# A change to a kernel

A Trainium2 kernel in raw Bass. Each change is traced through the code before it is run; then its result is given, and at the end why.

## The inputs

From the reference program:

~~~python
kernel_name = 'mk_flamingo_gated_d1_seqx_r4_4c2f77'
~~~

The reference program's inputs, by name, type and shape:

~~~text
x: float32 [4, 1024, 256]
ctx_1024: float32 [4, 64, 256]
mask_BxSxS2_if1: int32 [4, 1024, 64]
g_xattn: float32 [1]
g_ffn: float32 [1]
L0_xattn_Wq: float32 [256, 256]
L0_xattn_bq: float32 [256]
L0_xattn_Wk: float32 [256, 256]
L0_xattn_bk: float32 [256]
L0_xattn_Wv: float32 [256, 256]
L0_xattn_bv: float32 [256]
L0_xattn_Wo: float32 [256, 256]
L0_xattn_bo: float32 [256]
L0_ffn_Wr: float32 [256, 8]
L0_ffn_br: float32 [8]
L0_ffn_W1: float32 [8, 256, 1024]
L0_ffn_W2: float32 [8, 1024, 256]
~~~

## The kernel

This version passes the check below. Parts that the changes do not touch are left out, as marked.

~~~python
import concourse.bass as bass
from concourse import mybir
from contextlib import ExitStack
B, S, H = 4, 1024, 256
SK = 64
NH, DK = 16, 16
E, F = 8, 1024
P = 128
HC = H // P
BLK, T = 512, 4
NBLK = B * S // BLK
NPAIR = NH // 2
BIG = float(2.0 ** 100)
TT = 256
# ... lines 15 to 19 left out
C_MEAN, C_RSTD, C_COEF, C_ID, ROW = H, H + 1, H + 2, H + 3, H + 4
# ... lines 21 to 26 left out
def wait(eng, sem, value, passed=None):
    if not isinstance(value, int) or value > 0:
        eng.wait_ge(sem, value)
        if passed is not None and not isinstance(value, int):
            eng.sem_inc(passed, 1)
# ... lines 32 to 54 left out
POOL_CONST, SETUP_DVE, NCONST = 24, 41, 16
class Chain:
    def __init__(self, eng, sem, per):
        self.eng, self.sem, self.per = eng, sem, per
    def begin(self, k):
        self.base, self.n = self.per * k, 0
    def add(self, ins):
        self.n += 1
        return ins.then_inc(self.sem, 1)
    def sync(self):
        self.eng.wait_ge(self.sem, self.base + self.n)
    def link(self, ins):
        self.add(ins)
        self.sync()
    def end(self):
        assert self.n == self.per, (self.n, self.per)
def build(nc, x, ctxT, mask, maskT, g_xattn, g_ffn, WqT, bq, WkT, bk, WvT, bv, WoT, bo, Wr, br, W1, W2, out):
# ... lines 72 to 81 left out
    with ctx:
        def sem(name):
            return ctx.enter_context(nc.semaphore(name))
        def sb(name, shape, dt, scope=ctx):
            return scope.enter_context(nc.sbuf_tensor(name, shape, dt))
        bank = {n: ctx.enter_context(nc.psum_tensor(n, [P, 512], f32))
                for n in ("X0", "X1", "S0", "S1", "T0", "T1", "O0", "O1")}
        X, SC, TS, O = ([bank[f"{n}{i}"] for i in range(2)] for n in "XSTO")
        identf = sb("identf", [P, P], f32)
# ... lines 91 to 95 left out
        A = ExitStack()
# ... lines 97 to 105 left out
        base = sb("base", [P, E], f32, A)
# ... lines 107 to 125 left out
        kT = sb("kT", [P, HC, B, SK], f32, A)
        kT_h = sb("kT_h", [P, HC, B, SK], f32r, A)
        kT_l = sb("kT_l", [P, HC, B, SK], f32r, A)
        kbd = sb("kbd", [P, B, HC, (NH // 2) * SK], f32r, A)
        kp_h = sb("kp_h", [P, HC, 2 * SK], f32r, A)
# ... lines 131 to 138 stand in the diff
        mb = [sb(f"mb{i}", [P, T, SK], bf16, A) for i in range(2)]
        mx = [sb(f"mx{i}", [SK + NH, BLK], f32r, A) for i in range(2)]
        st = sb("st", [P, T, 6], f32, A)
# ... lines 142 to 150 left out
        NPB = 4
        p_f = [sb(f"p_f{i}", [P, BLK], f32, A) for i in range(NPB)]
        p_h = [sb(f"p_h{i}", [P, BLK], f32r, A) for i in range(NPB)]
        p_l = [sb(f"p_l{i}", [P, BLK], f32r, A) for i in range(NPB)]
        den = sb("den", [P, BLK], f32, A)
        rden = sb("rden", [P, BLK], f32, A)
# ... lines 157 to 159 left out
        pay = [sb(f"pay{i}", [P, T, ROW], f32, A) for i in range(2)]
        st2 = sb("st2", [P, T, 6], f32, A)
        mv2 = sb("mv2", [P, T, 2], f32, A)
        ve2 = sb("ve2", [P, T], f32, A)
        xn2 = sb("xn2", [P, T, H], f32, A)
        xn2T = sb("xn2T", [P, HC, BLK], f32, A)
        ez = sb("ez", [E, BLK], f32, A)
        e1 = sb("e1", [P, T, E], f32, A)
# ... lines 168 to 173 left out
        rk = sb("rk", [P, T, E], f32, A)
# ... lines 175 to 189 left out
        et = sb("et", [P, NT], f32, A)
        cs = sb("cs", [P, NT], f32, A)
        row_f = sb("row_f", [P, 2, NT], f32, A)
# ... lines 193 to 202 stand in the diff
            "stats1", "stats2", "eps1", "eps2", "chain_ctx", "chain_route", "chain_slot", "chain_tab", "chain_tab2",
            "tab_ready", "osc0", "osc1", "pool_passed", "sp_passed", "dve_passed", "pe_passed",
            "w1_in0", "w1_in1", "w2_in0", "w2_in1", "g_in0", "g_in1",
# ... lines 206 to 211 left out
        rows_in = [s["rows_in0"], s["rows_in1"]]
        sel_f = cn[0:SK + NH].rearrange("p c n -> p (c n)").rearrange("p (j h k) -> p j h k", h=2, k=SK)
        ctx_t = xn2T[:].rearrange("p c (b d k) -> p c b d k", b=B, d=2)
# ... lines 215 to 220 stand in the diff
                def const(dst, src):
                    sp.dma_start(dst, src).then_inc(s["consts_in"], 16)
# ... lines 223 to 230 stand in the diff
                    sp.dma_start(pay[b.h][:, :, 0:H], x_v[b.k]).then_inc(rows_in[b.h], 16)
                def step(n, a, b, c, d):
                    if n is not None and not (isinstance(n.k, int) and n.k == 0):
# ... lines 234 to 251 left out
            def _(pool):
# ... lines 253 to 276 left out
                done(pool.affine_select(out=identf[:], in_=identf[:], compare_op=ALU.not_equal, fill=1.0,
                                        base=0, pattern=[[-1, P]], channel_multiplier=1))
                done(pool.affine_select(out=before_bf[:], in_=before_bf[:], compare_op=ALU.is_gt, fill=0.0,
                                        base=0, pattern=[[1, P]], channel_multiplier=-1))
                done(pool.affine_select(out=headmask[:], in_=headmask[:], compare_op=ALU.is_ge, fill=0.0,
                                        base=0, pattern=[[-DK, NH // 2]], channel_multiplier=1))
                done(pool.affine_select(out=sel_f[0:SK], in_=sel_f[0:SK], compare_op=ALU.not_equal, fill=1.0,
                                        base=0, pattern=[[0, NPAIR], [0, 2], [-1, SK]], channel_multiplier=1))
# ... lines 285 to 289 left out
                done(pool.affine_select(out=tri[:], in_=tri[:], compare_op=ALU.is_ge, fill=0.0,
                                        base=0, pattern=[[1, E], [-1, E]], channel_multiplier=0))
                sync()
                done(pool.affine_select(out=headmask[:], in_=headmask[:], compare_op=ALU.is_ge, fill=0.0,
                                        base=DK - 1, pattern=[[DK, NH // 2]], channel_multiplier=-1))
# ... lines 295 to 299 left out
                    pool.dma_start(bins[E * CAP + h * half:E * CAP + (h + 1) * half, :].rearrange("(n p) c -> p n c", p=P),
                                   padding[:].unsqueeze(1).broadcast_to([P, half // P, ROW])).then_inc(scat[h], 16)
                def token_masks(a):
# ... lines 303 to 313 stand in the diff
                                       bo_b[:].unsqueeze(1).broadcast_to([P, T, H]),
                                       ALU.add).then_inc(s["xb_done"], 1)
                def rstd(b, moments, eps_out, result, ready, done_, steps):
                    wait(pool, ready, T * (b.k + 1), s["pool_passed"])
                    pool.tensor_scalar(eps_out[:], moments[:, :, 1], EPS, None, ALU.add).then_inc(steps, 1)
                    wait(pool, steps, b.k + 1, s["pool_passed"])
                    pool.tensor_tensor(result, eps_out[:], half_exp[:], ALU.pow).then_inc(done_, 1)
                def keys(m):
                    wait(pool, s["tsc_done"], NPAIR * 2 * m, s["pool_passed"])
                    for src, dst in ((kT_h, kp_h), (kT_l, kp_l)):
                        for c in range(HC):
                            pool.tensor_tensor(
                                dst[:, c, :].rearrange("p (h k) -> p h k", h=2),
                                src[:, c, m, :].bitcast(f32).unsqueeze(1).broadcast_to([P, 2, SK]),
                                halfmask[:].unsqueeze(2).broadcast_to([P, 2, SK]), ALU.mult)\
                                .then_inc(s["k_ready"], 1)
                def scatter(b):
                    wait(pool, s["slot_ready"], b.k + 1, s["pool_passed"])
                    wait(pool, s["pay_ready"], 2 * (b.k + 1), s["pool_passed"])
                    wait(pool, s["rstd2_ready"], b.k + 1, s["pool_passed"])
                    for t in range(T):
# ... lines 335 to 371 stand in the diff
                run_blocks(pool, step)
                for h in range(2):
                    wait(pool, scat[h], 16 + 16 * T * NBLK // 2, s["pool_passed"])
            @blk.scalar
            def _(act):
                act.wait_ge(s["consts_in"], 16 * NCONST)
                act.activation(tgt[:], tg[:], ACT.Tanh).then_inc(s["setup_act"], 1)
                def xn_hi(a, c):
                    act.wait_ge(s["xT_done"], HC * a.k + c + 1)
                    wait(act, s["q_done"], HC * a.k)
                    act.copy(xnT_h[:, c, :], X[c][:]).then_inc(s["xnT_hi"], 1)
                def q_hi(a):
                    for c in range(HC):
                        act.wait_ge(s["q_done"], HC * a.k + c + 1)
                        wait(act, s["tsc_done"], NPAIR * (a.k - 1))
                        act.activation(q_h[a.h][:, c, :], X[c][:], ACT.Identity, bias=bq_c[:, c:c + 1])\
                           .then_inc(s["q_hi"], 1)
                def maxima(a):
                    act.wait_ge(s["mxT_done"], a.k + 1)
                    act.copy(mx[a.h][SK:SK + NH, :], SC[0][0:NH, :]).then_inc(s["mx_ready"], 1)
                def exps(b, g):
# ... lines 393 to 399 stand in the diff
                        act.wait_ge(s["exp_done"], n + 1)
                        wait(act, s["pv_done"], n - NPB + 1)
                        act.copy(p_h[j % NPB][:], p_f[j % NPB][:]).then_inc(s["p_hi"], 1)
                def sums(b, g):
                    act.wait_ge(s["pv_done"], NPAIR * b.k + 2 * g + 2)
                    v, r = 64 * (g % 2), 64 - 64 * (g % 2)
                    if g % 2 == 0:
                        wait(act, s["ctx_done"], 2 * b.k + g // 2)
                        wait(act, (s["ctx_lo0"], s["ctx_lo1"])[g // 2], b.k)
                    act.copy(den[v:v + 64, :], O[g % 2][r:r + 64, :]).then_inc(s["den_ready"], 1)
                    act.copy(cn[v:v + 64, g // 2, :], O[g % 2][v:v + 64, :]).then_inc(s["den_ready"], 1)
                def ctx_high(b, c):
                    act.wait_ge(s["ctx_done"], 2 * b.k + c + 1)
                    wait(act, s["wo_done"], T * b.k)
                    act.copy(c_h[:, c, :], cn[:, c, :]).then_inc(s["ctx_hi"], 1)
# ... lines 415 to 418 left out
                def route_exp(c):
                    act.wait_ge(s["lg_done"], c.k + 1)
                    wait(act, s["ezT_done"], c.k)
                    act.activation(ez[:], X[0][0:E, :], ACT.Exp, bias=nbr_c[:, 0:1], scale=-1.0)\
                       .then_inc(s["ez_ready"], 1)
# ... lines 424 to 437 stand in the diff
                        sums(b, 0)
                        exps(b, 2)
                        sums(b, 1)
                        exps(b, 3)
                    if c is not None:
                        xn2_copy(c)
# ... lines 444 to 455 stand in the diff
            def _(dve):
                su = Chain(dve, s["setup_dve"], SETUP_DVE)
                su.begin(0)
# ... lines 459 to 470 left out
                su.add(dve.memset(vbd_l[:].bitcast(f32), 0.0))
                su.add(dve.tensor_scalar(nbr_c[:], br_c[:], -1.0, None, ALU.mult))
                dve.wait_ge(s["setup_act"], 1)
                su.add(dve.tensor_scalar(wos, wo_t, tgt[:, 0:1], None, ALU.mult))
                su.sync()
# ... lines 476 to 486 stand in the diff
                    dve.wait_ge(s["setup_pe"], c + 1)
                    su.add(dve.tensor_scalar(kT[:, c], X[c][:, 0:B * SK].rearrange("p (b k) -> p b k", b=B),
                                             bk_c[:, c:c + 1], DK ** -0.5, ALU.add, ALU.mult))
                su.sync()
                su.link(dve.tensor_copy(kT_h[:], kT[:]))
# ... lines 492 to 505 left out
                su.link(dve.tensor_scalar(bo_b[:], O[0][:, 0:H], tgt[:, 0:1], None, ALU.mult))
                su.end()
                def place_values(m):
                    wait(dve, s["pv_done"], NPAIR * 2 * m)
# ... lines 510 to 522 stand in the diff
                    wait(dve, ch.sem, ch.base + ch.n, s["dve_passed"])
                    for t in range(T):
                        dve.bn_aggr(moments[:, t, :], stats[:, t, :]).then_inc(ready, 1)
                lnc = Chain(dve, s["stats1"], T)
                ln2c = Chain(dve, s["stats2"], T)
# ... lines 528 to 532 left out
                def norm1(n):
                    dve.wait_ge(s["rstd_ready"], n.k + 1)
                    wait(dve, s["xT_done"], HC * n.k)
                    for t in range(T):
                        dve.tensor_scalar(xn[:, t, :], xt[n.h][:, t, :], mv[:, t, 0:1], rs[:, t:t + 1],
                                          ALU.subtract, ALU.mult).then_inc(s["xn_ready"], 1)
                def xn_lo(a):
                    for c in range(HC):
                        dve.wait_ge(s["xnT_hi"], HC * a.k + c + 1)
                        dve.tensor_tensor(xnT_l[:, c, :], X[c][:], xnT_h[:, c, :].bitcast(f32), ALU.subtract)\
                           .then_inc(s["xnT_ready"], 1)
                def q_lo(a):
                    for c in range(HC):
                        dve.wait_ge(s["q_hi"], HC * a.k + c + 1)
                        dve.scalar_tensor_tensor(q_l[a.h][:, c, :], X[c][:], bq_c[:, c:c + 1],
                                                 q_h[a.h][:, c, :].bitcast(f32), ALU.add, ALU.subtract)\
                           .then_inc(s["q_ready"], 1)
                def maxes(a, t):
                    for c in range(HC):
                        n = HC * T * a.k + HC * t + c
                        dve.wait_ge(s["tok_scored"], n + 1)
                        if t == 0 and c == 0:
# ... lines 555 to 565 stand in the diff
                        cch.begin(b.k)
                    dve.wait_ge(s["den_ready"], 8 * b.k + 4 * c + 4)
                    cch.link(dve.reciprocal(rden[:], den[:]))
                    dve.tensor_tensor(cn[:, c, :], cn[:, c, :], rden[:], ALU.mult).then_inc(s["ctx_done"], 1)
                def ctx_low(c):
                    dve.wait_ge(s["ctx_hi"], HC * (c.k + 1))
                    dve.tensor_tensor(c_l[:, 1, :], cn[:, 1, :], c_h[:, 1, :].bitcast(f32), ALU.subtract)\
                       .then_inc(s["ctx_lo1"], 1)
                def residual(b):
                    for u in range(2):
                        dve.wait_ge(s["wo_done"], T * b.k + 2 * u + 2)
# ... lines 577 to 583 stand in the diff
                    dve.wait_ge(s["x1_done"], 2 * (c.k + 1))
                    norm_stats(c, pay[c.h], st2, mv2, s["stat2_ready"], ln2c)
                def norm2(c):
                    dve.wait_ge(s["rstd2_ready"], c.k + 1)
                    wait(dve, s["x2T_done"], HC * c.k)
                    for t in range(T):
                        dve.tensor_scalar(xn2[:, t, :], pay[c.h][:, t, 0:H], mv2[:, t, 0:1],
                                          pay[c.h][:, t, C_RSTD:C_RSTD + 1], ALU.subtract, ALU.mult)\
                           .then_inc(s["xn2_ready"], 1)
                    dve.tensor_copy(pay[c.h][:, :, C_MEAN], mv2[:, :, 0]).then_inc(s["pay_ready"], 1)
                rch = Chain(dve, s["chain_route"], 7)
# ... lines 595 to 601 stand in the diff
                    rch.link(dve.tensor_tensor(eq[:], pr[:], pm[:].unsqueeze(2).broadcast_to([P, T, E]), ALU.is_equal))
                    rch.link(dve.tensor_tensor(w_[:], eq[:], prio[:].unsqueeze(1).broadcast_to([P, T, E]), ALU.mult))
                    rch.link(dve.tensor_reduce(wm[:], w_[:], AX.X, ALU.max))
# ... lines 605 to 607 left out
                    dve.tensor_copy(pay[c.h][:, :, C_ID], tokid[:]).then_inc(s["pay_ready"], 1)
                    rch.link(dve.tensor_scalar(tokid[:], tokid[:], float(BLK), None, ALU.add))
                    rch.end()
                sch = Chain(dve, s["chain_slot"], 4)
# ... lines 612 to 620 stand in the diff
                    sch.end()
# ... lines 622 to 656 stand in the diff
                        norm1_stats(n)
                    if a is not None:
# ... lines 659 to 666 stand in the diff
                dve.wait_ge(s["chain_slot"], 4 * NBLK)
                tc.link(dve.tensor_tensor(cnt[:], base[:], ecap[:], ALU.subtract))
                tc.link(dve.tensor_tensor(over[:], cnt[:].unsqueeze(2).broadcast_to([P, E, MIN_TILES]),
# ... lines 670 to 690 left out
            def _(pe):
                pe.wait_ge(s["consts_in"], 16 * NCONST)
                pe.wait_ge(s["pool_const"], POOL_CONST)
                for oc in range(HC):
                    for c in range(HC):
                        mm = pe.matmul(X[oc][:, 0:B * SK], wk_t[:, c, oc * P:(oc + 1) * P],
                                       ctx_t[:, c, :, 0, :], start=(c == 0), stop=(c == HC - 1))
                    mm.then_inc(s["setup_pe"], 1)
                for b in range(B):
                    o = SC[b // 2][:, (b % 2) * H:(b % 2 + 1) * H]
                    pe.matmul(o, ones_row[:], bv_r[:], start=True, stop=False)
                    for c in range(HC):
                        mm = pe.matmul(o, ctx_t[:, c, b].rearrange("p d k -> p (d k)"), wv_t[:, c, :],
                                       start=False, stop=(c == HC - 1))
                    if b % 2:
                        mm.then_inc(s["setup_pe"], 1)
                pe.matmul(O[0][:, 0:H], ones_row[:], bo_r[:], start=True, stop=True).then_inc(s["setup_pe"], 1)
                pe.wait_ge(s["setup_dve"], SETUP_DVE)
                def product(o, terms):
                    for n, (l, r) in enumerate(terms):
                        mm = pe.matmul(o, l, r, start=(n == 0), stop=(n == len(terms) - 1))
                    return mm
                def turn_x(a, c):
                    if c == 0:
                        wait(pe, s["q_ready"], HC * a.k)
                        wait(pe, s["ez_ready"], a.k - 2)
                    for t in range(T):
                        if c == 0:
                            pe.wait_ge(s["xn_ready"], T * a.k + t + 1)
                        mm = pe.transpose(X[c][:, t * P:(t + 1) * P], xn[:, t, c * P:(c + 1) * P], identf[:])
                    mm.then_inc(s["xT_done"], 1)
                def queries(a):
                    pe.wait_ge(s["xnT_ready"], HC * (a.k + 1))
                    for oc in range(HC):
                        o = slice(oc * P, (oc + 1) * P)
                        product(X[oc][:], [(w[:, c, o], z[:, c, :]) for c in range(HC) for w, z in
                                           ((wq_h, xnT_h), (wq_l, xnT_h), (wq_h, xnT_l))])\
# ... lines 728 to 741 stand in the diff
                                  start=False, stop=True).then_inc(s["tok_scored"], 1)
                def turn_maxima(a):
                    pe.wait_ge(s["max_done"], HC * T * (a.k + 1))
                    for t in range(T):
                        mm = pe.transpose(SC[0][0:NH, t * P:(t + 1) * P], smax[:, t, :], identf[:])
                    mm.then_inc(s["mxT_done"], 1)
# ... lines 748 to 753 stand in the diff
                        wait(pe, s["exp_done"], NPAIR * b.k + j - 1)
                        pe.matmul(TS[j % 2][:], sel[:, j, :], mx[b.h][:], start=True, stop=False)
                    for n, (kk, qq) in enumerate(((kp_h, q_h), (kp_l, q_h), (kp_h, q_l))):
                        for j in (2 * g, 2 * g + 1):
                            r, c = slice(32 * (j % 4), 32 * (j % 4) + 32), j // 4
                            mm = pe.matmul(TS[j % 2][:], kk[r, c, :], qq[b.h][r, c, :], start=False, stop=(n == 2))
                            if n == 2:
                                mm.then_inc(s["tsc_done"], 1)
                def values(b, g):
# ... lines 763 to 784 stand in the diff
                    pe.wait_ge(s["q_ready"], HC * min(c.k + 3, NBLK) if isinstance(c.k, int) else HC * (c.k + 3))
                    for i in range(HC):
                        for t in range(T):
                            if i == 0:
                                pe.wait_ge(s["xn2_ready"], T * c.k + t + 1)
                            mm = pe.transpose(X[i][:, t * P:(t + 1) * P], xn2[:, t, i * P:(i + 1) * P], identf[:])
                        mm.then_inc(s["x2T_done"], 1)
                def logits(c):
                    pe.wait_ge(s["xn2T_ready"], HC * (c.k + 1))
                    for i in range(HC):
                        mm = pe.matmul(X[0][0:E, :], wr_sb[:, i, :], xn2T[:, i, :], start=(i == 0), stop=(i == HC - 1))
# ... lines 796 to 809 stand in the diff
                                  start=(t == 0), stop=False, skip_group_check=True)
                    mm = pe.matmul(o, before_bf[:], onehot[:], start=False, stop=True, skip_group_check=True)
                    mm.then_inc(s["rank_done"], 1)
# ... lines 813 to 857 stand in the diff
        xe = sb("xe", [P, 2, H], f32)
        xeT_h = sb("xeT_h", [P, HC, TT], f32r)
        xeT_l = sb("xeT_l", [P, HC, TT], f32r)
# ... lines 861 to 870 left out
        HB = [bank[n] for n in ("S0", "S1", "T0", "T1")]
        w1_in, w2_in, g_in, osc = ([s[f"{n}{i}"] for i in range(2)] for n in ("w1_in", "w2_in", "g_in", "osc"))
        with nc.Block() as blk:
            @blk.sync
            def _(sp):
                def expert(b):
                    return sp.value_load(tab[0:1, 1, bass.ds(b.k, 1)], min_val=0, max_val=E - 1)
                def load_w1(b):
                    wait(sp, s["w1_ready"], b.k - 1, s["sp_passed"])
                    sp.dma_start(w1_raw[b.h][:], W1_v[bass.ds(expert(b), 1)].rearrange("e p c n -> p (e c) n"))\
                      .then_inc(w1_in[b.h], 16)
                def load_tile(b):
                    wait(sp, s["w2_ready"], b.k - 1, s["sp_passed"])
                    sp.dma_start(w2_raw[b.h][:], W2_v[bass.ds(expert(b), 1)].rearrange("e p c n -> p (e c) n"))\
                      .then_inc(w2_in[b.h], 16)
                    if isinstance(b.k, int) and b.k == 0:
                        sp.wait_ge(s["pads_done"], 16 * E)
                    wait(sp, s["o_ready"], 2 * (b.k - 1), s["sp_passed"])
# ... lines 889 to 907 left out
            def _(pool):
                def store(b):
                    wait(pool, s["o_ready"], 2 * (b.k + 1), s["pool_passed"])
# ... lines 911 to 919 left out
                for h in range(2):
                    wait(pool, osc[h], 32 * ((NT + 1 - h) // 2), s["pool_passed"])
# ... lines 922 to 954 left out
            def _(dve):
# ... lines 956 to 963 left out
                def normalize(a):
# ... lines 965 to 967 left out
                    for t in range(2):
                        dve.tensor_scalar(xe[:, t, :], g[:, t, 0:H], g[:, t, C_MEAN:C_MEAN + 1],
                                          g[:, t, C_RSTD:C_RSTD + 1], ALU.subtract, ALU.mult).then_inc(s["xe_ready"], 1)
# ... lines 971 to 1005 left out
            def _(pe):
                def turn(a):
                    wait(pe, s["xeT_ready"], a.k)
                    for t in range(2):
                        pe.wait_ge(s["xe_ready"], 2 * a.k + t + 1)
                        for c in range(HC):
                            mm = pe.transpose(X[0][:, c * TT + t * P:c * TT + (t + 1) * P],
                                              xe[:, t, c * P:(c + 1) * P], identf[:])
                    mm.then_inc(s["xeT_done"], 1)
                def first_layer(a, u):
# ... lines 1016 to 1019 left out
                    for f in (2 * u, 2 * u + 1):
# ... lines 1021 to 1023 left out
                        for n, (l, r) in enumerate(terms):
                            mm = pe.matmul(HB[u][:, (f % 2) * TT:(f % 2 + 1) * TT], l, r,
                                           start=(n == 0), stop=(n == len(terms) - 1))
                    mm.then_inc(s["l1_done"], 1)
                def second_layer(b, t, chunks):
# ... lines 1029 to 1032 left out
                    for f in chunks:
                        if t == 0 and f % 2 == 0:
                            pe.wait_ge(s["h_ready"], NU * b.k + f // 2 + 1)
                        for n, (hh, ww) in enumerate(((h_h, w2_h), (h_h, w2_l), (h_l, w2_h))):
                            mm = pe.matmul(O[t][:, 0:H], hh[b.h][:, f, z], ww[b.h][:, f, :],
# ... lines 1038 to 1082 left out
~~~

## The check

Each version is built for the chip and then run in the instruction-level simulator with its race detector on. The run must end, and the outputs must be finite and agree with the reference within bounds. A version can fail by a data race, a semaphore race, a deadlock, NaN or inf, wrong values, a read of memory that it has not written, or a refusal by the build. The simulator fills memory that was never written with NaN and refuses most reads of bytes that still belong to an earlier tile. The race detector takes semaphore waits and drains, with what follows from them, as order. Queue order serves between TensorE's matmuls and transposes, except in the row-tile case below; on another engine it does not order a compute instruction's write after an earlier compute instruction's read, whatever the distance. It also counts as data races, when nothing orders them, two engines on one PSUM bank and 32-partition quadrant, reads included; two matmuls from different row tiles of one tiling mode into one bank and quadrant; and two Pool instructions in which different Q7 cores both read or both write the same 16 partitions, the cores being counted from each operand's start partition. A wait on an engine's compute instruction covers its earlier compute instructions. Most reads of SBUF or PSUM bytes last written under another tensor's name are refused, padding included.

## Change 1, to the kernel above

~~~diff
--- before.py
+++ after.py
@@ -131,8 +131,9 @@
         kp_l = sb("kp_l", [P, HC, 2 * SK], f32r, A)
         v_h = sb("v_h", [P, B, H], f32r, A)
         v_l = sb("v_l", [P, B, H], f32r, A)
-        vbd_h = sb("vbd_h", [P, NPAIR, P], f32r, A)
-        vbd_l = sb("vbd_l", [P, NPAIR, P], f32r, A)
+        VSTEP = P + 2 * DK
+        vbd_h = sb("vbd_h", [P, HC, 4, VSTEP], f32r, A)
+        vbd_l = sb("vbd_l", [P, HC, 4, VSTEP], f32r, A)
         xt = [sb(f"xt{i}", [P, T, H], f32, A) for i in range(2)]
         mi = [sb(f"mi{i}", [P, T, SK], i32, A) for i in range(2)]
         miT = [sb(f"miT{i}", [SK, BLK], i32, A) for i in range(2)]
@@ -193,10 +194,10 @@
         s = {n: sem(n) for n in (
             "consts_in", "x_in0", "x_in1", "m_in0", "m_in1",
             "pool_const", "setup_dve", "setup_act", "setup_pe",
-            "mask_ready", "xb_done", "rstd_ready", "rstd2_ready", "k_ready", "v_ready",
+            "tmask_ready", "kmask_ready", "xb_done", "rstd_ready", "rstd2_ready", "k_ready", "v_ready",
             "stat_ready", "xn_ready", "xT_done", "xnT_hi", "xnT_ready", "q_done", "pads_done", "rows_in0", "rows_in1", "den_ready", "ezT_done", "ez_used", "q_hi", "q_ready",
             "tok_scored", "max_done", "mxT_done", "mx_ready",
-            "tsc_done", "exp_done", "p_hi", "p_even", "p_odd", "pv_done", "ctx_done", "ctx_hi", "ctx_lo0", "ctx_lo1", "wo_done",
+            "tsc_done", "exp_done", "p_hi", "p_lo_pool", "p_lo_dve", "pv_done", "ctx_done", "ctx_hi", "ctx_lo0", "ctx_lo1", "wo_done",
             "x1_done",
             "stat2_ready", "xn2_ready", "x2T_done", "xn2T_ready", "lg_done", "ez_ready", "pay_ready",
             "onehot_ready", "rank_done", "slot_ready", "scat0", "scat1",
@@ -215,6 +216,11 @@
         wos, wv_t = xn[:, 0:HC, :], xn[:, HC:2 * HC, :]
         wk_t, wq_t = xn2[:, 0:HC, :], xn2[:, HC:2 * HC, :]
         wo_t = rden[:].rearrange("p (c n) -> p c n", c=HC)
+        def wait_p_low(eng, k, j):
+            if 4 <= j < 6:
+                wait(eng, s["p_lo_dve"], 2 * k + j - 3)
+            else:
+                wait(eng, s["p_lo_pool"], 6 * k + (j if j < 4 else j - 2) + 1)
         with nc.Block() as blk:
             @blk.sync
             def _(sp):
@@ -223,8 +229,9 @@
                 def load(n):
                     wait(sp, s["xn_ready"], T * (n.k - 1), s["sp_passed"])
                     sp.dma_start(xt[n.h][:], x_v[n.k]).then_inc(x_in[n.h], 16)
-                    wait(sp, s["mask_ready"], 2 * (n.k - 1), s["sp_passed"])
+                    wait(sp, s["tmask_ready"], n.k - 1, s["sp_passed"])
                     sp.dma_start(mi[n.h][:], mask_v[n.k]).then_inc(m_in[n.h], 16)
+                    wait(sp, s["kmask_ready"], n.k - 1, s["sp_passed"])
                     sp.dma_start(miT[n.h][:], maskT_v[n.m, n.h]).then_inc(m_in[n.h], 16)
                 def load_rows(b):
                     wait(sp, scat[b.h], 16 + 16 * T * b.m, s["sp_passed"])
@@ -303,11 +310,11 @@
                     wait(pool, m_in[a.h], 32 * (a.m + 1), s["pool_passed"])
                     wait(pool, s["tok_scored"], 2 * T * (a.k - 1), s["pool_passed"])
                     pool.tensor_scalar(mb[a.h][:], mi[a.h][:], 0.0, -BIG, ALU.is_equal, ALU.mult)\
-                        .then_inc(s["mask_ready"], 1)
+                        .then_inc(s["tmask_ready"], 1)
                 def key_masks(a):
                     wait(pool, s["tsc_done"], NPAIR * (a.k - 1), s["pool_passed"])
                     pool.tensor_scalar(mx[a.h][0:SK, :], miT[a.h][:], 0.0, -BIG, ALU.is_equal, ALU.mult)\
-                        .then_inc(s["mask_ready"], 1)
+                        .then_inc(s["kmask_ready"], 1)
                 def bias_rows(b):
                     wait(pool, rows_in[b.h], 16 * (b.m + 1), s["pool_passed"])
                     pool.tensor_tensor(pay[b.h][:, :, 0:H], pay[b.h][:, :, 0:H],
@@ -335,37 +342,36 @@
                         pool.indirect_dma_start(
                             out=bins, out_offset=bass.IndirectOffsetOnAxis(ap=slot[b.h][:, t:t + 1], axis=0),
                             in_=pay[b.h][:, t, :], in_offset=None).then_inc(scat[b.h], 16)
-                def split_odd(b, g):
-                    i = (2 * g + 1) % NPB
-                    wait(pool, s["p_hi"], NPAIR * b.k + 2 * g + 2, s["pool_passed"])
-                    pool.tensor_tensor(p_l[i][:], p_f[i][:], p_h[i][:].bitcast(f32), ALU.subtract)\
-                        .then_inc(s["p_odd"], 1)
+                def split(b, g):
+                    for j in (2 * g, 2 * g + 1):
+                        i = j % NPB
+                        wait(pool, s["p_hi"], NPAIR * b.k + j + 1, s["pool_passed"])
+                        pool.tensor_tensor(p_l[i][:], p_f[i][:], p_h[i][:].bitcast(f32), ALU.subtract)\
+                            .then_inc(s["p_lo_pool"], 1)
                 def ctx_low(b):
                     wait(pool, s["ctx_hi"], HC * b.k + 1, s["pool_passed"])
                     pool.tensor_tensor(c_l[:, 0, :], cn[:, 0, :], c_h[:, 0, :].bitcast(f32), ALU.subtract)\
                         .then_inc(s["ctx_lo0"], 1)
                 def step(n, a, b, c, d):
                     if b is not None:
-                        split_odd(b, 0)
+                        split(b, 0)
+                        split(b, 1)
                     if a is not None:
                         token_masks(a)
-                    if b is not None:
-                        split_odd(b, 1)
-                    if a is not None:
-                        key_masks(a)
+                    if c is not None:
+                        rstd(c, mv2, ve2, pay[c.h][:, :, C_RSTD], s["stat2_ready"], s["rstd2_ready"], s["eps2"])
                     if d is not None:
                         scatter(d)
-                    if c is not None:
-                        rstd(c, mv2, ve2, pay[c.h][:, :, C_RSTD], s["stat2_ready"], s["rstd2_ready"], s["eps2"])
-                    if b is not None:
-                        split_odd(b, 2)
-                        ctx_low(b)
+                    if b is not None:
+                        split(b, 3)
                     if n is not None:
                         rstd(n, mv, ve, rs[:], s["stat_ready"], s["rstd_ready"], s["eps1"])
                     if b is not None:
-                        split_odd(b, 3)
-                    if a is not None and a.h == 0:
-                        keys(a.m)
+                        ctx_low(b)
+                    if a is not None:
+                        key_masks(a)
+                        if a.h == 0:
+                            keys(a.m)
                     if b is not None:
                         bias_rows(b)
                 wait(pool, s["setup_dve"], SETUP_DVE, s["pool_passed"])
@@ -393,7 +399,10 @@
                     for j in (2 * g, 2 * g + 1):
                         n = NPAIR * b.k + j
                         act.wait_ge(s["tsc_done"], n + 1)
-                        wait(act, (s["p_even"], s["p_odd"])[j % 2], 4 * b.k + g - 1)
+                        if j >= NPB:
+                            wait_p_low(act, b.k, j - NPB)
+                        else:
+                            wait_p_low(act, b.k - 1, j - NPB + NPAIR)
                         act.activation(p_f[j % NPB][:], TS[j % 2][:], ACT.Exp).then_inc(s["exp_done"], 1)
                     for j in (2 * g, 2 * g + 1):
                         n = NPAIR * b.k + j
@@ -424,14 +433,12 @@
                 def step(n, a, b, c, d):
                     if a is not None:
                         xn_hi(a, 0)
+                        xn_hi(a, 1)
                     if b is not None:
                         exps(b, 0)
-                    if a is not None:
-                        xn_hi(a, 1)
+                        exps(b, 1)
                     if c is not None:
                         ctx_high(c, 1)
-                    if b is not None:
-                        exps(b, 1)
                     if a is not None:
                         q_hi(a)
                     if b is not None:
@@ -444,12 +451,12 @@
                     if b is not None:
                         ctx_high(b, 0)
                         sums(b, 2)
+                    if a is not None:
+                        maxima(a)
                     if c is not None:
                         route_exp(c)
                     if b is not None:
                         sums(b, 3)
-                    if a is not None:
-                        maxima(a)
                 act.wait_ge(s["setup_dve"], SETUP_DVE)
                 run_blocks(act, step)
             @blk.vector
@@ -476,11 +483,10 @@
                 su.add(dve.tensor_tensor(wq_l[:], wq_t, wq_h[:].bitcast(f32), ALU.subtract))
                 su.add(dve.tensor_copy(wo_h[:], wos))
                 for h2 in range(2):
-                    for j2 in range(2):
-                        for odd in range(2):
-                            o = SK * (1 - odd) + 32 * j2 + DK * h2
-                            su.add(dve.memset(vbd_h[h2 * SK:(h2 + 1) * SK].rearrange("p (g o j) c -> p g o j c", j=2, o=2)
-                                              [:, :, odd, j2, o:o + DK].bitcast(f32), 1.0))
+                    for i in range(4):
+                        o = P * i + (SK if i < 2 else 0) + 2 * DK * (i % 2) + DK * h2
+                        su.add(dve.memset(vbd_h[h2 * SK:(h2 + 1) * SK].rearrange("p c i n -> p c (i n)")
+                                          [:, :, o:o + DK].bitcast(f32), 1.0))
                 su.sync()
                 su.add(dve.tensor_tensor(wo_l[:], wos, wo_h[:].bitcast(f32), ALU.subtract))
                 for c in range(HC):
@@ -510,13 +516,10 @@
                     for src, dst in ((v_h, vbd_h), (v_l, vbd_l)):
                         for h2 in range(2):
                             r = slice(h2 * SK, (h2 + 1) * SK)
-                            for j2 in range(2):
-                                for odd in range(2):
-                                    o = SK * odd + 32 * j2 + DK * h2
-                                    dve.tensor_copy(
-                                        dst[r].rearrange("p (g o j) c -> p g o j c", j=2, o=2)[:, :, odd, j2, o:o + DK],
-                                        src[r, m, :].rearrange("p (g o j h d) -> p g o j h d", o=2, j=2, h=2, d=DK)
-                                        [:, :, odd, j2, h2, :]).then_inc(s["v_ready"], 1)
+                            dve.tensor_copy(
+                                dst[r, :, :, DK * h2:DK * h2 + DK],
+                                src[r, m, :].rearrange("p (c i h d) -> p c i h d", i=4, h=2, d=DK)[:, :, :, h2, :])\
+                                .then_inc(s["v_ready"], 1)
                 def norm_stats(b, src, stats, moments, ready, ch):
                     for t in range(T):
                         ch.add(dve.bn_stats(stats[:, t, :], src[:, t, 0:H]))
@@ -555,11 +558,12 @@
                             wait(dve, s["mxT_done"], a.k)
                         dve.tensor_reduce(smax[:, t, c * 8:c * 8 + 8], SC[c][:].rearrange("p (h k) -> p h k", k=SK),
                                           AX.X, ALU.max).then_inc(s["max_done"], 1)
-                def split_even(b, g):
-                    i = 2 * g % NPB
-                    dve.wait_ge(s["p_hi"], NPAIR * b.k + 2 * g + 1)
-                    dve.tensor_tensor(p_l[i][:], p_f[i][:], p_h[i][:].bitcast(f32), ALU.subtract)\
-                       .then_inc(s["p_even"], 1)
+                def split(b, g):
+                    for j in (2 * g, 2 * g + 1):
+                        i = j % NPB
+                        dve.wait_ge(s["p_hi"], NPAIR * b.k + j + 1)
+                        dve.tensor_tensor(p_l[i][:], p_f[i][:], p_h[i][:].bitcast(f32), ALU.subtract)\
+                           .then_inc(s["p_lo_dve"], 1)
                 cch = Chain(dve, s["chain_ctx"], HC)
                 def context(b, c):
                     if c == 0:
@@ -577,7 +581,7 @@
                         if u == 0:
                             dve.wait_ge(s["xb_done"], b.k + 1)
                         dve.tensor_tensor(pay[b.h][:, 2 * u:2 * u + 2, 0:H],
-                                          O[u][:].rearrange("p (t c) -> p t c", t=2),
+                                          SC[u][:].rearrange("p (t c) -> p t c", t=2),
                                           pay[b.h][:, 2 * u:2 * u + 2, 0:H], ALU.add).then_inc(s["x1_done"], 1)
                 def norm2_stats(c):
                     ln2c.begin(c.k)
@@ -595,7 +599,7 @@
                 def route(c):
                     rch.begin(c.k)
                     dve.wait_ge(s["ezT_done"], c.k + 1)
-                    rch.link(dve.tensor_scalar(e1[:], SC[1][:, 64:64 + T * E].rearrange("p (t e) -> p t e", e=E),
+                    rch.link(dve.tensor_scalar(e1[:], O[1][:, 64:64 + T * E].rearrange("p (t e) -> p t e", e=E),
                                                1.0, None, ALU.add))
                     rch.link(dve.reciprocal(pr[:], e1[:]))
                     rch.link(dve.tensor_reduce(pm[:], pr[:], AX.X, ALU.max))
@@ -612,9 +616,9 @@
                 def slots(c):
                     sch.begin(c.k)
                     dve.wait_ge(s["rank_done"], c.k + 1)
-                    sch.link(dve.tensor_tensor(rk[:], SC[1][:, 0:T * E].rearrange("p (t e) -> p t e", t=T),
+                    sch.link(dve.tensor_tensor(rk[:], O[1][:, 0:T * E].rearrange("p (t e) -> p t e", t=T),
                                                base[:].unsqueeze(1).broadcast_to([P, T, E]), ALU.add))
-                    sch.add(dve.tensor_tensor(base[:], base[:], SC[1][:, T * E:(T + 1) * E], ALU.add))
+                    sch.add(dve.tensor_tensor(base[:], base[:], O[1][:, T * E:(T + 1) * E], ALU.add))
                     sch.add(dve.tensor_tensor(rsel[:], rk[:], onehot[:, 0:T, :], ALU.mult))
                     sch.sync()
                     sch.link(dve.tensor_reduce(slot_f[:], rsel[:], AX.X, ALU.add))
@@ -622,35 +626,33 @@
                     dve.wait_ge(scat[c.h], 16 + 16 * T * c.m)
                     dve.tensor_copy(slot[c.h][:], slot_f[:]).then_inc(s["slot_ready"], 1)
                 def step(n, a, b, c, d):
+                    if a is not None:
+                        xn_lo(a)
+                    if c is not None:
+                        context(c, 1)
                     if b is not None and b.h == 0:
                         place_values(b.m)
-                    if a is not None:
-                        xn_lo(a)
                     if c is not None:
                         ctx_low(c)
-                    if b is not None:
-                        split_even(b, 0)
                     if d is not None:
                         route(d)
-                    if b is not None:
-                        split_even(b, 1)
+                    if a is not None:
+                        q_lo(a)
                     if c is not None:
                         residual(c)
                         norm2_stats(c)
                     if d is not None:
                         slots(d)
                     if a is not None:
-                        q_lo(a)
                         maxes(a, 0)
+                    if b is not None:
+                        split(b, 2)
                     if c is not None:
                         norm2(c)
-                    if b is not None:
-                        split_even(b, 2)
                     if a is not None:
                         maxes(a, 1)
                     if b is not None:
                         context(b, 0)
-                        split_even(b, 3)
                     if a is not None:
                         maxes(a, 2)
                     if n is not None:
@@ -659,8 +661,6 @@
                         maxes(a, 3)
                     if n is not None:
                         norm1(n)
-                    if b is not None:
-                        context(b, 1)
                 run_blocks(dve, step)
                 tc = Chain(dve, s["chain_tab"], 10)
                 tc.begin(0)
@@ -728,14 +728,14 @@
                             .then_inc(s["q_done"], 1)
                 def token_scores(a, t):
                     pe.wait_ge(s["q_hi"], HC * (a.k + 1))
-                    pe.wait_ge(s["mask_ready"], 2 * (a.k + 1))
+                    pe.wait_ge(s["tmask_ready"], a.k + 1)
                     for c in range(HC):
                         n = HC * T * a.k + HC * t + c
                         wait(pe, s["max_done"], n - 1)
                         if t == 0 and c == 0:
                             wait(pe, s["mx_ready"], a.k)
-                        if t == 0 and c == 1:
-                            wait(pe, s["slot_ready"], a.k - 2)
+                        if t == 0:
+                            wait(pe, s["x1_done"], 2 * (a.k - 2) + c + 1)
                         pe.matmul(SC[c][:], q_h[a.h][:, c, t * P:(t + 1) * P], kbd[:, a.m, c, :],
                                   start=True, stop=False)
                         pe.matmul(SC[c][:], ident_bf[:], mb[a.h][:, t, :].unsqueeze(1).broadcast_to([P, NH // 2, SK]),
@@ -748,6 +748,7 @@
                 def key_scores(b, g):
                     if g == 0:
                         pe.wait_ge(s["mx_ready"], b.k + 1)
+                        pe.wait_ge(s["kmask_ready"], b.k + 1)
                         pe.wait_ge(s["k_ready"], 2 * HC * (b.m + 1))
                         pe.wait_ge(s["q_ready"], HC * (b.k + 1))
                     for j in (2 * g, 2 * g + 1):
@@ -763,22 +764,26 @@
                     if g >= 2:
                         pe.wait_ge(s["den_ready"], 8 * b.k + 2 * g - 2)
                     if g == 0:
-                        pe.wait_ge(s["v_ready"], 16 * (b.m + 1))
-                    if g < 2:
-                        wait(pe, s["x1_done"], 2 * (b.k - 1) + 2)
+                        pe.wait_ge(s["v_ready"], 4 * (b.m + 1))
+                    if g == 1:
+                        wait(pe, s["slot_ready"], b.k - 1)
                     for j in (2 * g, 2 * g + 1):
                         i = j % NPB
-                        pe.wait_ge((s["p_even"], s["p_odd"])[j % 2], 4 * b.k + g + 1)
+                        wait_p_low(pe, b.k, j)
                         for n, (vv, pp) in enumerate(((vbd_h, p_h), (vbd_l, p_h), (vbd_h, p_l))):
-                            mm = pe.matmul(O[g % 2][:], vv[:, j, :], pp[i][:], start=(j % 2 == 0 and n == 0),
+                            v = vv[:, j // 4].rearrange("p i n -> p (i n)")[:, P * (j % 4):P * (j % 4 + 1)]
+                            mm = pe.matmul(O[g % 2][:], v, pp[i][:], start=(j % 2 == 0 and n == 0),
                                            stop=(j % 2 == 1 and n == 2))
                         mm.then_inc(s["pv_done"], 1)
                 def project(b):
                     pe.wait_ge(s["ctx_lo0"], b.k + 1)
                     pe.wait_ge(s["ctx_lo1"], b.k + 1)
+                    k = min(b.k + 2, NBLK) if isinstance(b.k, int) else b.k + 2
+                    pe.wait_ge(s["max_done"], HC * T * k)
+                    pe.wait_ge(s["mx_ready"], k)
                     for t in range(T):
                         z = slice(t * P, (t + 1) * P)
-                        product(O[t // 2][:, (t % 2) * H:(t % 2 + 1) * H],
+                        product(SC[t // 2][:, (t % 2) * H:(t % 2 + 1) * H],
                                 [(l[:, c, z], w[:, c, :]) for c in range(HC) for l, w in
                                  ((c_h, wo_h), (c_h, wo_l), (c_l, wo_h))]).then_inc(s["wo_done"], 1)
                 def turn_x2(c):
@@ -796,14 +801,13 @@
                     mm.then_inc(s["lg_done"], 1)
                 def turn_logits(c):
                     wait(pe, s["ez_ready"], c.k + 1, s["pe_passed"])
-                    wait(pe, s["max_done"], HC * T * (min(c.k + 3, NBLK) if isinstance(c.k, int) else c.k + 3),
-                         s["pe_passed"])
+                    wait(pe, s["den_ready"], 8 * (min(c.k + 2, NBLK) if isinstance(c.k, int) else c.k + 2), s["pe_passed"])
                     for t in range(T):
-                        mm = pe.transpose(SC[1][:, 64 + t * E:64 + (t + 1) * E], ez[:, t * P:(t + 1) * P], identf[0:E, 0:E])
+                        mm = pe.transpose(O[1][:, 64 + t * E:64 + (t + 1) * E], ez[:, t * P:(t + 1) * P], identf[0:E, 0:E])
                     mm.then_inc(s["ezT_done"], 1)
                 def ranks(c):
                     pe.wait_ge(s["onehot_ready"], c.k + 1)
-                    o = SC[1][:, 0:(T + 1) * E].rearrange("p (t e) -> p t e", e=E)
+                    o = O[1][:, 0:(T + 1) * E].rearrange("p (t e) -> p t e", e=E)
                     for t in range(T):
                         pe.matmul(o[:, t + 1:T + 1, :], ones_bf[:],
                                   onehot[:, t:t + 1, :].broadcast_to([P, T - t, E]),
@@ -813,45 +817,44 @@
                 def step(n, a, b, c, d):
                     if a is not None:
                         turn_x(a, 0)
+                        turn_x(a, 1)
+                    if b is not None:
+                        key_scores(b, 0)
                     if d is not None:
                         turn_logits(d)
                     if b is not None:
-                        key_scores(b, 0)
-                    if a is not None:
-                        turn_x(a, 1)
-                    if b is not None:
                         key_scores(b, 1)
+                    if a is not None:
+                        queries(a)
+                    if b is not None:
+                        values(b, 0)
                     if c is not None:
                         project(c)
+                    if b is not None:
+                        key_scores(b, 2)
                     if d is not None:
                         ranks(d)
-                    if a is not None:
-                        queries(a)
-                    if b is not None:
-                        values(b, 0)
-                        key_scores(b, 2)
+                    if b is not None:
+                        values(b, 1)
                     if a is not None:
                         token_scores(a, 0)
                     if b is not None:
-                        values(b, 1)
+                        key_scores(b, 3)
                     if a is not None:
                         token_scores(a, 1)
-                    if b is not None:
-                        key_scores(b, 3)
                     if c is not None:
                         turn_x2(c)
+                    if b is not None:
+                        values(b, 2)
                     if a is not None:
                         token_scores(a, 2)
-                    if b is not None:
-                        values(b, 2)
+                        token_scores(a, 3)
                     if c is not None:
                         logits(c)
                     if a is not None:
-                        token_scores(a, 3)
+                        turn_maxima(a)
                     if b is not None:
                         values(b, 3)
-                    if a is not None:
-                        turn_maxima(a)
                 run_blocks(pe, step)
         A.close()
         g_sb = [sb(f"g{i}", [P, 2, ROW], f32) for i in range(2)]
~~~

### Trace

**Step 1. Hunks in order.**
- `vbd_h`/`vbd_l` become `[P, HC, 4, 160]`.
- `mask_ready` splits into `tmask_ready`/`kmask_ready`. `p_even`/`p_odd` become `p_lo_pool`/`p_lo_dve`.
- `wait_p_low` is added. SP `load` gets one wait per mask buffer.
- Pool splits j = 0–3, 6, 7 into `p_l`, and its steps are reordered.
- ACT: `exps` waits through `wait_p_low`, and the order changes.
- DVE: memsets of ones and `place_values` are rewritten. `split` covers j = 4, 5. `residual` reads SC. `route`/`slots` read O[1]. `context(·,1)` moves into the next step, as `context(c, 1)`.
- PE: waits and banks follow: `project` goes to SC, `turn_logits`/`ranks` to O[1], and steps are reordered.

**Step 2. Is the skewed `vbd` the same matrix?** The matmul takes flat columns 128i to 128i+127 of 640. Values are written at flat 160i + 16·h2, which is column 32i + 16·h2 of slice i: 0, 32, 64, 96. Block i+1 starts at column 32i + 160 of slice i, outside it. Ones go to 64, 96, 0, 32 for i = 0..3, which equals the old `SK * (1 - odd) + 32 * j2` with i = 2·odd + j2. The flat ones at 64, 224, 256, 416 miss the values at 0, 160, 320, 480. The memsets stay at 2·4 = 8, so `SETUP_DVE` holds. Copies per m are 2·2 = 4, matching `4 * (b.m + 1)`. Shapes are [64, 2, 4, 16] on both sides. `vbd_l` is zeroed whole; the zeroing of `vbd_h` is in left-out lines. Growth is 2 KiB per partition.

**Step 3. Do the split counts agree?** Pool gives six increments per block: j = 0..3 map to 6k+1..6k+4, and j = 6, 7 to 6k+5, 6k+6. DVE gives 2k+1, 2k+2 for j = 4, 5. For block 0, `wait_p_low(act, -1, 4..7)` asks for −1, 0, −1, 0, and `wait` skips these. At k = 3, j = 7 asks 24, the end of four blocks. Each semaphore has one incrementing engine.

**Step 4. Masks.** The load of block n overwrites `mi[n.h]` of block n−2. `tmask_ready >= n.k - 1` means blocks through n−2 were read. `kmask_ready` does the same for `miT`. `key_scores` adds `kmask_ready >= b.k + 1` beside `mx_ready`, covering both halves of `mx`.

**Step 5. Which blocks meet in one step?** `turn_x2` wants `q_ready` through c+2, and `turn_logits` wants `den_ready` 8·(d+2). Thus n = i, a = i−1, b = i−2, c = i−3, d = i−4.

**Step 6. Bank O.** `turn_logits(d)` writes O[1] after `den_ready >= 8*(d.k+2)`, so all sums of block c are done. `values(b, 1)` waits `slot_ready >= b.k - 1`, hence `slots(d)` has read O[1]. At i = 3 there is no d. Does `values(1, 0)` overwrite O[0] under `sums(0, 2)`? Its `wait_p_low` follows Pool's split, which follows `p_hi` of block 1, and ACT issued that after `sums(0, 3)`. A wait on it covers the earlier ACT reads, so this is ordered.

**Step 7. Bank SC.** `project(c)` waits `max_done` and `mx_ready` through c+1 = b, the last token scores. `token_scores(a, 0)` waits `x1_done >= 2*(a.k-2)+c+1`, so each SC bank has been read by `residual`. In the drain steps, `ctx_lo1` comes from DVE after the previous `residual`, which orders the next `project`.

**Step 8. A cycle among queues?** DVE `context(c,1)` needs `den_ready` of the previous step. `ctx_low(c)` needs ACT `ctx_high(c,1)` after `exps(b,1)`, which needs `key_scores(b,1)`; ahead of that on PE stand `turn_x(a)` and `turn_logits(d)`, fed from the previous step. `residual` needs `project(c)` after `values(b,0)`, fed by Pool's first splits. `sums(b,0)` needs `ctx_done >= 2*b.k`, given by `context(c,1)`. No cycle appears.

**Step 9. Does `context` still sync its own chain when cut over two steps?** The lines are `if c == 0:`, `cch.begin(b.k)`, then `cch.link(dve.reciprocal(rden[:], den[:]))`, then the multiply reading `rden`. `begin` stores `self.base = self.per * k` in the Python object, and `sync` waits `self.base + self.n`. Formerly both halves ran in one `step`, so one `k` served both. Now `context(c, 1)` stands near the head of the step, and uses whatever base the previously *emitted* `context(b, 0)` stored.

Unrolled in Python this would be right: emitted step i−1 stored 2·(i−3), and c.k at step i is i−3. But the code treats k as possibly not an integer: `if isinstance(b.k, int) else b.k + 2` in the new `project`, the `not isinstance(value, int)` test in `wait`, and `b.h`/`b.m` beside `b.k`. Phase one therefore seems to have a device loop, with h fixed per emitted step, hence two steps per trip. `run_blocks` is left out, so its exact trips are inferred.

**Step 10. Trips.** NBLK = 8; all five stages are present for i = 4..7, two trips of two steps.
- Prologue step i = 3 stores base = 2·1 = 2, n = 1, an integer.
- Trip 1, i = 4, c.k = 1: link makes n = 2 and waits `chain_ctx >= 4`. Four reciprocals were issued, so this is right.
- i = 5: base came from the same body's first step, symbolic, and is right.
- Trip 2, i = 6, c.k = 3: the same emitted instruction still waits 4. By then `chain_ctx` counts blocks 0–2 (6) plus the first half of block 3 (7). The needed value is 8; the wait on 4 passes at once.

So `dve.tensor_tensor(cn[:, 1, :], cn[:, 1, :], rden[:], ...)` follows `reciprocal` into `rden` with no wait covering that write. The Trainium skill's VectorE page says the DRAIN does not make a same-engine read-after-write safe without a semaphore. `den_ready` precedes the reciprocal and does not help.

**Step 11. After the loop.** Step i = 8 would use a base holding the loop's symbolic k outside its loop: a wrong count, a hang, or a refusal are conceivable there. In execution, the second trip comes earlier.

**Step 12. Weighing.** Layout, counts, banks and queue order close. The moved `context(c, 1)` leaves a stale chain base, which on the second trip leaves the write and read of `rden` unordered on every schedule. The forecast is a data race, with a build refusal or hang from the post-loop base next, and a pass if blocks are wholly unrolled.

Verdict before the run: it fails with a data race (chance of passing: 10 in 100).

### Result

The version failed with a data race.

~~~text
RaceCondition: Single-core race (core 0)
READ(rden) without proper synchronization with prior op WRITE(rden) which is DVE instruction #284, but this READ is only synchronized with DVE instructions through #281.
Prior Instruction I-1589 : DVE Reciprocal wait:S[den_ready]>=R[DVE_tmp_1586] out=[dt.float32@rden_set:[[512, 128], [1, 512]]] in=[dt.float32@den_set:[[512, 128], [1, 512]]]  update:S[chain_ctx]++1
Current Instruction I-1591 : DVE TensorTensor wait:S[chain_ctx]>=4 out=[dt.float32@cn_set+512:[[1024, 128], [1, 512]]] in=[dt.float32@cn_set+512:[[1024, 128], [1, 512]], dt.float32@rden_set:[[512, 128], [1, 512]]] op=AluOpType.mult  update:S[ctx_done]++1
~~~

## Trying a fix

Steps 9 and 10 found it: I-1591 reads `rden` behind the stale `chain_ctx` wait of 4, so the reciprocal I-1589 (DVE #284) is uncovered and order reaches only #281. Each half of `context` has to derive its count from its own block: `2 * b.k + c + 1`.

~~~diff
--- before.py
+++ after.py
@@ -567,6 +567,6 @@
                 cch = Chain(dve, s["chain_ctx"], HC)
                 def context(b, c):
-                    if c == 0:
-                        cch.begin(b.k)
+                    cch.begin(b.k)
+                    cch.n = c
                     dve.wait_ge(s["den_ready"], 8 * b.k + 4 * c + 4)
                     cch.link(dve.reciprocal(rden[:], den[:]))
~~~

`link` now waits for `2 * b.k + c + 1`, exactly the reciprocals issued so far, in the loop and in the drain steps. Reuse of `rden` stays ordered through `ctx_done`, `sums` and `den_ready`. The other printed chains begin and finish inside one call. What remains is one more symbolic count on DVE and a fault in the later blocks or the drain that the race hid; both look less likely than a pass. Chance of passing: 82 in 100.

The patched version passed the check.

The run confirms that the check is met; the patched version was not run on a chip. The patch cures the fault, adds no order beyond that pair's and gives up no overlap or part of the change. No other printed place needs mending. "The other printed chains begin and finish inside one call" rests in part on left-out lines: the `begin` of `lnc` and the last lines of `tc` are not printed.

## Why change 1 failed

`begin` stores `self.base` while the program is emitted, and the emitted wait keeps it: a base that depends on the block and is held in a Python object is right on each trip of a device loop only if the emitted loop body computes it from the loop's `k`, for the block that the wait serves, ahead of that wait. The step that uses it need not be the one that computes it: at i = 5 the base came from the body's first step and was right. The rule comes from the code and the message. Before the change both halves stood in one `step`, so `context(b, 0)` refreshed the base. By the Trainium skill's VectorE page, a chip can read stale `rden` too (not run).

The trace in hindsight. The forecast was right, and steps 9 and 10 decided it; both hold.

The loop form and the trips in them were inferred, since `run_blocks` is left out. The register in the `den_ready` wait beside a constant `chain_ctx` wait now confirms a device loop; the trip itself is not printed.

The doubt of step 11, a loop-time base used after the loop, is not settled by the first result. The patched version lacks it, because each half calls `begin` itself.

To carry over. When a change moves half of a semaphore chain into another pipeline step, check that the base of its wait is computed ahead of it inside the same loop body, from the loop's `k`; at the head of a device loop body, a base that the prologue left in a Python object is still the prologue's constant on every trip.
